# A Pool fill of a scratch tile beside the neighbour gathers of the attention stage

A Trainium2 kernel in raw Bass, reviewed for correctness before it was run.

## The reference

~~~python
import numpy as np
import jax
import jax.numpy as jnp
def _softmax(x, axis=-1):
    return jax.nn.softmax(x, axis=axis)
def _gelu(x):
    return jax.nn.gelu(x, approximate=True)
def _silu(x):
    return jax.nn.silu(x)
def _sigmoid(x):
    return jax.nn.sigmoid(x)
def _layernorm(x, axis=-1, eps=1e-05):
    m = jnp.mean(x, axis=axis, keepdims=True)
    v = jnp.var(x, axis=axis, keepdims=True)
    return (x - m) / jnp.sqrt(v + eps)
def _scatter_add(tgt, idx, src, axis=0):
    return tgt.at[idx].add(src)
def _segment_sum(src, seg, n):
    return jax.ops.segment_sum(src, seg, n)
kernel_name = 'mk_gnn_resnorm_d2_gnn_r8_ce1a88'
def setup_inputs(seed: int=0):
    np.random.seed(seed)
    _w = jnp.asarray
    def _rec_inputs():
        import jax
        import jax.numpy as jnp
        _gk = jax.random.key(seed)
        x = -0.0003713 + 1 * jax.random.normal(jax.random.fold_in(_gk, 1), (6250, 256), jnp.float32)
        _s = jax.random.randint(jax.random.fold_in(_gk, 2), (100000,), 0, 6250, jnp.int32)
        _d = jax.random.randint(jax.random.fold_in(_gk, 3), (100000,), 0, 6250, jnp.int32)
        _loop = jnp.arange(6250, dtype=jnp.int32)
        src = jnp.concatenate([_s, _d, _loop])
        dst = jnp.concatenate([_d, _s, _loop])
        _o = jnp.argsort(dst, stable=True)
        src = src[_o]
        dst = dst[_o]
        edge_attr_128 = -0.000128692 + 0.999872 * jax.random.normal(jax.random.fold_in(_gk, 12), (206250, 128), jnp.float32)
        edge_attr_64 = -5.3897e-05 + 0.999841 * jax.random.normal(jax.random.fold_in(_gk, 13), (206250, 64), jnp.float32)
        return (x, src, dst, edge_attr_128, edge_attr_64)
    x, src, dst, edge_attr_128, edge_attr_64 = _rec_inputs()
    def _L0_gnn_setup():
        import jax, jax.numpy as jnp
        import numpy as np
        N_NODES = 6250
        N_EDGES = 50000
        D_NODE = 256
        D_EDGE = 64
        LN_EPS = 1e-06
        def _layer_norm(x, scale, bias):
            mu = jnp.mean(x, axis=-1, keepdims=True)
            var = jnp.mean(jnp.square(x - mu), axis=-1, keepdims=True)
            return (x - mu) * jax.lax.rsqrt(var + LN_EPS) * scale + bias
        def _glorot(key, shape):
            fan_in, fan_out = shape
            std = jnp.sqrt(2.0 / (fan_in + fan_out))
            return std * jax.random.normal(key, shape, dtype=jnp.float32)
        def _relu_mlp_skip(x, Ws, bs):
            n = len(Ws)
            for i, (W, b) in enumerate(zip(Ws, bs)):
                y = x @ W + b
                if i < n - 1:
                    y = jax.nn.relu(y)
                x = x + y if y.shape[-1] == x.shape[-1] else y
            return x
        key = jax.random.key(seed)
        ks = jax.random.split(key, 10)
        inp = {'nodes': jax.random.normal(ks[0], (N_NODES, D_NODE), dtype=jnp.float32), 'edges': jax.random.normal(ks[1], (N_EDGES, D_EDGE), dtype=jnp.float32), 'senders': jax.random.randint(ks[2], (N_EDGES,), 0, N_NODES, dtype=jnp.int32), 'receivers': jax.random.randint(ks[3], (N_EDGES,), 0, N_NODES, dtype=jnp.int32), 'W_message': _glorot(ks[4], (D_NODE + D_EDGE, D_NODE)), 'mlp_W0': _glorot(ks[5], (D_NODE, D_NODE)), 'mlp_b0': jnp.zeros((D_NODE,), jnp.float32), 'mlp_W1': _glorot(ks[6], (D_NODE, D_NODE)), 'mlp_b1': jnp.zeros((D_NODE,), jnp.float32), 'mlp_W2': _glorot(ks[7], (D_NODE, D_NODE)), 'mlp_b2': jnp.zeros((D_NODE,), jnp.float32), 'ln_aggr_scale': jnp.ones((D_NODE,), jnp.float32), 'ln_aggr_bias': jnp.zeros((D_NODE,), jnp.float32), 'ln_out_scale': jnp.ones((D_NODE,), jnp.float32), 'ln_out_bias': jnp.zeros((D_NODE,), jnp.float32)}
        return inp
    _L0_gnn_all = _L0_gnn_setup()
    _L0_gnn_in = {k: v for k, v in _L0_gnn_all.items() if k in ('W_message', 'mlp_W0', 'mlp_b0', 'mlp_W1', 'mlp_b1', 'mlp_W2', 'mlp_b2', 'ln_aggr_scale', 'ln_aggr_bias', 'ln_out_scale', 'ln_out_bias')}
    del _L0_gnn_all
    def _L1_gnn_setup():
        import jax, jax.numpy as jnp
        import numpy as np
        SLOPE = 0.2
        N_NODES = 1250
        N_EDGES = 40000
        D_NODE = 256
        D_EDGE = 128
        D_HID = 256
        key = jax.random.key(seed)
        ks = jax.random.split(key, 10)
        node_features = jax.random.normal(ks[0], (N_NODES, D_NODE), dtype=jnp.float32)
        edge_features = jax.random.normal(ks[1], (N_EDGES, D_EDGE), dtype=jnp.float32)
        edge_index = jax.random.randint(ks[2], (2, N_EDGES), 0, N_NODES, dtype=jnp.int64)
        def lin(k, fan_in, fan_out):
            lim = 1.0 / np.sqrt(fan_in)
            kw, kb = jax.random.split(k)
            W = jax.random.uniform(kw, (fan_in, fan_out), minval=-lim, maxval=lim, dtype=jnp.float32)
            b = jax.random.uniform(kb, (fan_out,), minval=-lim, maxval=lim, dtype=jnp.float32)
            return (W, b)
        w_W, w_b = lin(ks[3], D_NODE, D_HID)
        ew_W, ew_b = lin(ks[4], D_EDGE, D_HID)
        a_W, a_b = lin(ks[5], 3 * D_HID, 1)
        return {'node_features': node_features, 'edge_features': edge_features, 'edge_index': edge_index, 'w_W': w_W, 'w_b': w_b, 'ew_W': ew_W, 'ew_b': ew_b, 'a_W': a_W, 'a_b': a_b}
    _L1_gnn_all = _L1_gnn_setup()
    _L1_gnn_in = {k: v for k, v in _L1_gnn_all.items() if k in ('w_W', 'w_b', 'ew_W', 'ew_b', 'a_W', 'a_b')}
    del _L1_gnn_all
    return {'x': x, 'src': src, 'dst': dst, 'edge_attr_128': edge_attr_128, 'edge_attr_64': edge_attr_64, 'L0_gnn_W_message': _L0_gnn_in['W_message'], 'L0_gnn_mlp_W0': _L0_gnn_in['mlp_W0'], 'L0_gnn_mlp_b0': _L0_gnn_in['mlp_b0'], 'L0_gnn_mlp_W1': _L0_gnn_in['mlp_W1'], 'L0_gnn_mlp_b1': _L0_gnn_in['mlp_b1'], 'L0_gnn_mlp_W2': _L0_gnn_in['mlp_W2'], 'L0_gnn_mlp_b2': _L0_gnn_in['mlp_b2'], 'L0_gnn_ln_aggr_scale': _L0_gnn_in['ln_aggr_scale'], 'L0_gnn_ln_aggr_bias': _L0_gnn_in['ln_aggr_bias'], 'L0_gnn_ln_out_scale': _L0_gnn_in['ln_out_scale'], 'L0_gnn_ln_out_bias': _L0_gnn_in['ln_out_bias'], 'L1_gnn_w_W': _L1_gnn_in['w_W'], 'L1_gnn_w_b': _L1_gnn_in['w_b'], 'L1_gnn_ew_W': _L1_gnn_in['ew_W'], 'L1_gnn_ew_b': _L1_gnn_in['ew_b'], 'L1_gnn_a_W': _L1_gnn_in['a_W'], 'L1_gnn_a_b': _L1_gnn_in['a_b']}
def reference(x, src, dst, edge_attr_128, edge_attr_64, L0_gnn_W_message, L0_gnn_mlp_W0, L0_gnn_mlp_b0, L0_gnn_mlp_W1, L0_gnn_mlp_b1, L0_gnn_mlp_W2, L0_gnn_mlp_b2, L0_gnn_ln_aggr_scale, L0_gnn_ln_aggr_bias, L0_gnn_ln_out_scale, L0_gnn_ln_out_bias, L1_gnn_w_W, L1_gnn_w_b, L1_gnn_ew_W, L1_gnn_ew_b, L1_gnn_a_W, L1_gnn_a_b):
    import jax
    import jax.numpy as jnp
    def _L0_gnn_ref(nodes, edges, senders, receivers, W_message, mlp_W0, mlp_b0, mlp_W1, mlp_b1, mlp_W2, mlp_b2, ln_aggr_scale, ln_aggr_bias, ln_out_scale, ln_out_bias):
        import jax, jax.numpy as jnp
        import numpy as np
        N_NODES = 6250
        N_EDGES = 50000
        D_NODE = 256
        D_EDGE = 64
        LN_EPS = 1e-06
        def _layer_norm(x, scale, bias):
            mu = jnp.mean(x, axis=-1, keepdims=True)
            var = jnp.mean(jnp.square(x - mu), axis=-1, keepdims=True)
            return (x - mu) * jax.lax.rsqrt(var + LN_EPS) * scale + bias
        def _glorot(key, shape):
            fan_in, fan_out = shape
            std = jnp.sqrt(2.0 / (fan_in + fan_out))
            return std * jax.random.normal(key, shape, dtype=jnp.float32)
        def _relu_mlp_skip(x, Ws, bs):
            n = len(Ws)
            for i, (W, b) in enumerate(zip(Ws, bs)):
                y = x @ W + b
                if i < n - 1:
                    y = jax.nn.relu(y)
                x = x + y if y.shape[-1] == x.shape[-1] else y
            return x
        total_nodes = nodes.shape[0]
        sender_features = nodes[senders]
        msg_in = jnp.concatenate([sender_features, edges], axis=-1)
        messages = msg_in @ W_message
        agg = jax.ops.segment_sum(messages, receivers, num_segments=total_nodes)
        h = _layer_norm(jax.nn.relu(agg) + nodes, ln_aggr_scale, ln_aggr_bias)
        nodes_out = _relu_mlp_skip(h, [mlp_W0, mlp_W1, mlp_W2], [mlp_b0, mlp_b1, mlp_b2])
        nodes_new = _layer_norm(nodes + nodes_out, ln_out_scale, ln_out_bias)
        return nodes_new
    def _L1_gnn_ref(node_features, edge_features, edge_index, w_W, w_b, ew_W, ew_b, a_W, a_b):
        import jax, jax.numpy as jnp
        import numpy as np
        SLOPE = 0.2
        N_NODES = 1250
        N_EDGES = 40000
        D_NODE = 256
        D_EDGE = 128
        D_HID = 256
        N = node_features.shape[0]
        lrelu = lambda x: jax.nn.leaky_relu(x, negative_slope=SLOPE)
        h = lrelu(node_features @ w_W + w_b)
        edge_h = lrelu(edge_features @ ew_W + ew_b)
        tgt = edge_index[0]
        nbr = edge_index[1]
        h_i = h[tgt]
        h_j = h[nbr]
        e_ij = jnp.concatenate([h_i, h_j, edge_h], axis=-1) @ a_W + a_b
        seg_max = jax.ops.segment_max(e_ij, tgt, num_segments=N)
        ex = jnp.exp(e_ij - seg_max[tgt])
        seg_sum = jax.ops.segment_sum(ex, tgt, num_segments=N)
        alpha = ex / seg_sum[tgt]
        msg = alpha * h_j
        out = jax.ops.segment_sum(msg, tgt, num_segments=N)
        return lrelu(out)
    edge_index = jnp.stack([src, dst])
    x = _layernorm(x + _L0_gnn_ref(x, edge_attr_64, src, dst, L0_gnn_W_message, L0_gnn_mlp_W0, L0_gnn_mlp_b0, L0_gnn_mlp_W1, L0_gnn_mlp_b1, L0_gnn_mlp_W2, L0_gnn_mlp_b2, L0_gnn_ln_aggr_scale, L0_gnn_ln_aggr_bias, L0_gnn_ln_out_scale, L0_gnn_ln_out_bias), axis=-1)
    x = _layernorm(x + _L1_gnn_ref(x, edge_attr_128, edge_index, L1_gnn_w_W, L1_gnn_w_b, L1_gnn_ew_W, L1_gnn_ew_b, L1_gnn_a_W, L1_gnn_a_b), axis=-1)
    return x
_drawn_inputs = setup_inputs
def setup_inputs(seed=0):
    import zlib
    import numpy as np
    out = dict(_drawn_inputs(seed))
    spreads = {'L0_gnn_mlp_b0': (0.0, 0.276),
     'L0_gnn_mlp_b1': (0.0, 0.342),
     'L0_gnn_mlp_b2': (0.0, 0.336),
     'L0_gnn_ln_aggr_scale': (1.0, 0.2),
     'L0_gnn_ln_aggr_bias': (0.0, 0.1),
     'L0_gnn_ln_out_scale': (1.0, 0.2),
     'L0_gnn_ln_out_bias': (0.0, 0.1)}
    factors = {'edge_attr_128': 6.929, 'L1_gnn_ew_W': 7.481, 'L1_gnn_ew_b': 37.354, 'L1_gnn_a_W': 5.187}
    for name, (base, spread) in spreads.items():
        noise = np.random.default_rng([zlib.crc32(name.encode()), seed]).standard_normal(out[name].shape)
        drawn = base * np.exp(spread * noise) if base else spread * noise
        out[name] = jnp.asarray(drawn.astype(out[name].dtype))
    for name, factor in factors.items():
        out[name] = (out[name] * factor).astype(out[name].dtype)
    return out
~~~

## The kernel before

This version passed the check below.

Parts that the change does not touch are left out, as marked.

~~~python
from contextlib import ExitStack
import concourse.bass as bass
from concourse import mybir
ALU = mybir.AluOpType
ACT = mybir.ActivationFunctionType
F32 = mybir.dt.float32
BF16 = mybir.dt.bfloat16
I32 = mybir.dt.int32
U32 = mybir.dt.uint32
U16 = mybir.dt.uint16
AX = mybir.AxisListType
P = 128
GROUPS = (7, 7, 7, 7, 6)
TURN = len(GROUPS)
CH = sum(GROUPS)
TOFF = tuple(sum(GROUPS[:u]) for u in range(TURN))
L = 16
U = 2
TILES = L * U
EB = 4
SUMS = (5, 5, 5, 4, 4, 4, 4, 4)
HR = 4
SA = sum(SUMS)
NB_SUMS = len(SUMS)
SLOPE = 0.2
LN_EPS = 1e-6
RES_EPS = 1e-5
MASKED = -1e38
WHOLE = 12582912.0
LOWEST = -1e37
# ... lines 31 to 39 left out
def build(nc, a, n_nodes, n_edges):
    z = sizes(n_nodes, n_edges)
    NT, NB, GP, RT, EP, NPM, NCH = (z[n] for n in ("tiles", "blocks", "gp", "rec_tiles", "passes", "most_passes", "chunks"))
    USED, NTA = z["used"], z["sum_tiles"]
    NH = NB + 1
    D = a["x"].shape[1]
    DE0 = a["edge64"].shape[2]
    W0 = D + DE0
    KC = D // P
    HW = D + 2
    NS = NT // L
    NCK = z["block_chunks"]
    LAST_ROWS = n_nodes - (NB - 1) * P
    RC = -(-(RT + P) // P)
    SPAN = RC * P * P
    DUMP = RT * P
    FAR = 4096.0
    DST = 1 << (NB * P - 1).bit_length()
    NBP = NB + NB % 2
# ... lines 59 to 61 left out
    EIGHT = 8
    assert NB < EIGHT * EIGHT and NS <= P
    AT_ONCE = P // (2 * EIGHT)
    PIECE = 512 // (AT_ONCE * EIGHT)
    PIECE_TILES = PIECE * L
    PIECES = [(g, min(PIECE, NS - g)) for g in range(0, NS, PIECE)]
    CELL_BANKS = 7
    nodetab = nc.dram_tensor("nodetab", [NH * P, HW], F32, kind="Internal").ap()
    C = -(-(NPM + 1) // P)
    tab_rows = nc.dram_tensor("tab_rows", [3, C * P], I32, kind="Internal").ap()
    base_rows = nc.dram_tensor("base_rows", [P, C * 2], BF16, kind="Internal").ap()
    x1_rows = nc.dram_tensor("x1_rows", [NH * P, D], F32, kind="Internal").ap()
    recs = nc.dram_tensor("recs", [2 * SPAN, 1], F32, kind="Internal").ap()
    with ExitStack() as top:
        def sb(name, shape, dt=F32, ctx=top):
            return ctx.enter_context(nc.sbuf_tensor(name, shape, dt))
        def sem(name, ctx=top):
            return ctx.enter_context(nc.semaphore(name))
# ... lines 80 to 85 left out
        def stage_sem(name):
            return nc.alloc_semaphore(name=name)
        pairs = [top.enter_context(nc.psum_tensor(f"bank{i}", [P, 1024], F32)) for i in range(4)]
# ... lines 89 to 151 left out
        with ExitStack() as ctx:
# ... lines 153 to 246 left out
            W_LOADS = 1 + 3 + 6 + 1 + KC * 5 + 1 + 3
            block = ctx.enter_context(nc.Block())
            @block.sync
            def _(sp):
# ... lines 251 to 284 left out
                sp.wait_ge(tables_in, 4 * 16)
            @block.gpsimd
            def _(pool):
                nc.gpsimd.iota(iota_i[:], pattern=[[1, P]], base=0, channel_multiplier=0).then_inc(iota_done, 1)
                nc.gpsimd.iota(lane_i[:], pattern=[[1, 1]], base=0, channel_multiplier=1).then_inc(iota_done, 1)
                nc.gpsimd.iota(gnum_i[:], pattern=[[1, GP]], base=0, channel_multiplier=GP).then_inc(iota_done, 1)
                nc.gpsimd.iota(gnum_ci[:], pattern=[[1, NCK + 1]], base=0, channel_multiplier=0).then_inc(iota_done, 1)
                nc.gpsimd.iota(pass_ni[:], pattern=[[1, C]], base=0, channel_multiplier=C).then_inc(iota_done, 1)
                nc.gpsimd.memset(blank[:], 0.0).then_inc(blank_ready, 1)
                nc.gpsimd.memset(r_all[:], 0.0).then_inc(blank_ready, 1)
                for b in range(2):
                    nc.gpsimd.memset(is_over[b][:], 0.0).then_inc(cleared, 1)
                nc.gpsimd.memset(cells[:], 0.0).then_inc(cleared, 1)
                pool.wait_ge(cand_ready, 1)
                nc.gpsimd.partition_all_reduce(best[:].rearrange("p a b -> p (a b)"), cand[:].rearrange("p a b -> p (a b)"),
                                               P, bass.bass_isa.ReduceOp.max).then_inc(best_ready, 1)
            @block.tensor
# ... lines 302 to 542 left out
        with ExitStack() as ctx:
# ... lines 544 to 556 left out
            HALF = (NBP + L) // 2
# ... lines 558 to 600 left out
            TR, ND, YT = banks[7][:, 0:(KC + 1) * P], banks[7][:, 0:D], banks[7][:, D:2 * D]
            TRI = banks[4][:, 0:N2]
            LOGITS = (banks[0], banks[1], banks[2], banks[3], banks[6])
            RING = [b for many in (5, 4, 5, 4, 5, 4, 5) for b in range(many)]
            assert len(RING) == TILES
            SINCE = [next(n for n in range(1, TILES + 1) if RING[(kk - n) % TILES] == RING[kk]) for kk in range(TILES)]
            def logits_of(kk):
                return LOGITS[RING[kk % TILES]][:, 0:D + 2]
            SORT, TURNED, S_PS = banks[4][:, 0:3 * N2], banks[4][0:N2, 3 * N2:3 * N2 + P], banks[5][:, 0:W0]
            assert 3 * N2 + P <= 512
            Y0, LOG0, SUM0 = TILES, max(n - kk for kk, n in enumerate(SINCE)), NB_SUMS
            STARTS = [sum(SUMS[:j]) for j in range(NB_SUMS)]
            BATCH = [j for j, n in enumerate(SUMS) for _ in range(n)]
            FIRST, LAST = 3, 30
            GATHER_AT = [11 + s * (TILES - 1) // SA for s in range(SA)]
            SUM_AT = [FIRST + s * (LAST - FIRST + 1) // SA for s in range(SA)]
# ... lines 617 to 625 left out
            def _(sp):
# ... lines 627 to 644 left out
                wait_alone(sp, (nx["tab_out"], n * 16 + 16))
            @block.gpsimd
            def _(pool):
                p_ = nc.gpsimd
                def write(p, u):
                    wait_alone(pool, (o["rows_ready"], p * U + (u + 1)), (o["at_ready"], p * U + (u + 1)), (rows_out, p * (U * 16) + u * 16))
# ... lines 651 to 800 left out
            def _(act):
                s = nc.scalar
                AHEAD = 3
# ... lines 804 to 821 left out
                SUM_KK = [SUM_AT[at] for at in STARTS]
# ... lines 823 to 916 left out
            def _(dve):
# ... lines 918 to 965 left out
                SLOT_TILES = TILES // 4
# ... lines 967 to 1017 left out
                NDV = 16
# ... lines 1019 to 1079 left out
                SUM_KK = [SUM_AT[s] for s in STARTS]
# ... lines 1081 to 1157 left out
                for kk in sorted(node):
                    node[kk](n)
        early.close()
        with ExitStack() as ctx:
            clear_after(ctx)
            hb = sb("hb_again", [P, L, NB], BF16, ctx)
            hf = sb("hf_again", [P, NB, L + 1], F32, ctx)
            keep = sb("keep_again", [P, NB, L + 1], BF16, ctx)
            upto = sb("upto_again", [P, NB, L + 1], F32, ctx)
            mine = sb("mine_again", [P, L, NB], F32, ctx)
            rank = sb("rank_again", [P, L], F32, ctx)
            slot = sb("slot_again", [P, L, P], F32, ctx)
            tagged = sb("tagged_again", [P, L, 2, NBP], F32, ctx)
            key_now = sb("key_now", [P, L], F32, ctx)
            out_rows = sb("rows_again", [P, P], F32, ctx)
            rel = sb("rel_again", [P, 1], F32, ctx)
            rem = sb("rem", [P, 1], F32, ctx)
            any_left = sb("any_left", [P, 1], F32, ctx)
            at_f = sb("at_f", [P, 1], F32, ctx)
            at_now = sb("at_again", [P, 1], I32, ctx)
            found = stage_sem("found")
            tri_ready = stage_sem("tri_again")
            step_done = stage_sem("step_again")
            slot_ready = stage_sem("slot_again_ready")
            sorted_ready = stage_sem("sorted_again_ready")
            rows_ready = stage_sem("rows_again_ready")
            place_step = stage_sem("place_step")
            sent = stage_sem("sent")
            again_out = stage_sem("again_out")
            block = ctx.enter_context(nc.Block())
            TRI, SORT = banks[6][:, 0:NB], banks[4][0:N2, 0:P]
            def redone(eng, group, again):
                n = eng.value_load(redo[0:1, 0:1], min_val=1, max_val=NS)
                with eng.Fori(0, n) as g:
                    lo = eng.value_load(q_start[0:1, bass.ds(g, 1)], min_val=0, max_val=NS * (L + 1))
                    hi = eng.value_load(q_end[0:1, bass.ds(g, 1)], min_val=1, max_val=NS * (L + 1))
                    group(g)
                    with eng.Fori(lo, hi) as q:
                        again(q)
            @block.vector
            def _(dve):
                v = nc.vector
                NG_STEPS = 8
                v.memset(tagged[:], 0.0)
                v.memset(keep[:, :, 1:L + 1], 1.0)
                v.memset(keep[:, :, 0:1], 0.0)
                def group(g):
                    count = [0]
                    def step(ins):
                        count[0] += 1
                        ins.then_inc(step_done, 1)
                        wait_alone(dve, (step_done, g * NG_STEPS + count[0]))
                    flat = "p b t -> p (b t)"
                    tiles = bass.ds(g * L, L)
                    step(v.tensor_tensor(hf[:, :, 1:L + 1], hi_f[:, tiles].unsqueeze(1).to_broadcast([P, NB, L]),
                                         iota_b[:, 0:NB].unsqueeze(2).to_broadcast([P, NB, L]), ALU.is_equal))
                    wait_alone(dve, (sorted_ready, q_now(g) + 1))
                    v.tensor_copy(hb[:], hf[:, :, 1:L + 1].rearrange("p b t -> p t b")).then_inc(found, 1)
                    wait_alone(dve, (tri_ready, g + 1))
                    step(v.tensor_copy(hf[:, :, 0], TRI))
                    step(v.tensor_tensor_scan(upto[:].rearrange(flat), keep[:].rearrange(flat), hf[:].rearrange(flat), 0.0,
                                              ALU.mult, ALU.add))
                    step(v.tensor_tensor(mine[:], upto[:, :, 1:L + 1].rearrange("p b t -> p t b"), hb[:], ALU.mult))
                    step(v.tensor_reduce(rank[:], mine[:], AX.X, ALU.add))
                    cells = [P, L, NB]
                    step(v.tensor_reduce(key_now[:], key[:, :, tiles].rearrange("p n t -> p t n"), AX.X, ALU.add))
                    step(v.tensor_tensor(tagged[:, :, 0, 0:NB], hb[:], key_now[:].unsqueeze(2).to_broadcast(cells), ALU.mult))
                    step(v.tensor_tensor(tagged[:, :, 1, 0:NB], hb[:], r_all[:, bass.ds(g * L + TILES, L)].unsqueeze(2).to_broadcast(cells),
                                         ALU.mult))
                    assert count[0] == NG_STEPS
                def q_now(g):
                    return dve.value_load(q_start[0:1, bass.ds(g, 1)], min_val=0, max_val=NS * (L + 1))
                def again(q):
                    wait_alone(dve, (sorted_ready, q + 1))
                    v.tensor_tensor(slot[:], iota_one[:].unsqueeze(1).to_broadcast([P, L, P]),
                                    rank[:].unsqueeze(2).to_broadcast([P, L, P]), ALU.is_equal).then_inc(slot_ready, 1)
                    wait_alone(dve, (slot_ready, q * 2 + 1))
                    v.tensor_scalar(rank[:], rank[:], -float(P), None, ALU.add).then_inc(slot_ready, 1)
                    wait_alone(dve, (slot_ready, q * 2 + 2))
                dve.sem_inc(sorted_ready, 1)
                dve.sem_inc(rows_ready, 1)
                redone(dve, group, again)
            @block.tensor
            def _(pe):
                mm = nc.tensor.matmul
                def group(g):
                    pe.wait_ge(found, g + 1)
                    for t in range(L):
                        ins = mm(TRI, below_bf[:], hb[:, t, :], start=(t == 0), stop=(t == L - 1))
                    ins.then_inc(tri_ready, 1)
                def again(q):
                    pe.wait_ge(slot_ready, q * 2 + 1)
                    pe.wait_ge(rows_ready, q + 1)
                    for t in range(L):
                        ins = mm(SORT, tagged[:, t, :, :].rearrange("p f b -> p (f b)"), slot[:, t, :], start=(t == 0),
                                 stop=(t == L - 1))
                    ins.then_inc(sorted_ready, 1)
                redone(pe, group, again)
            @block.scalar
            def _(act):
                s = nc.scalar
                def again(q):
                    act.wait_ge(sorted_ready, q + 2)
                    act.wait_ge(sent, q + 1)
                    s.copy(out_rows[0:N2, :], SORT).then_inc(rows_ready, 1)
                redone(act, lambda g: None, again)
            @block.gpsimd
            def _(pool):
                p = nc.gpsimd
                def group(g):
                    lo = pool.value_load(q_start[0:1, bass.ds(g, 1)], min_val=0, max_val=NS * (L + 1))
                    p.tensor_copy(rel[:], at_rel[:, bass.ds(g, 1)]).then_inc(place_step, 1)
                    p.tensor_copy(rem[:], left[:, bass.ds(g, 1)]).then_inc(place_step, 1)
                    wait_alone(pool, (place_step, g * 2 + lo * 6 + 2))
                def again(q, g):
                    def step(n, ins):
                        ins.then_inc(place_step, 1)
                        wait_alone(pool, (place_step, g * 2 + q * 6 + (2 + n)))
                    step(1, p.tensor_scalar(any_left[:], rem[:], 0.0, None, ALU.is_gt))
                    step(2, p.tensor_tensor(at_f[:], rel[:], any_left[:], ALU.mult))
                    step(3, p.tensor_tensor(at_f[:], at_f[:], dump[:], ALU.add))
                    step(4, p.tensor_scalar(rem[:], rem[:], -float(P), None, ALU.add))
                    step(5, p.tensor_scalar(rel[:], rel[:], float(P), None, ALU.add))
                    step(6, p.tensor_copy(at_now[:], at_f[:]))
                    wait_alone(pool, (rows_ready, q + 2))
                    pool.indirect_dma_start(out=recs, out_offset=bass.IndirectOffsetOnAxis(ap=at_now[0:N2, :].bitcast(U32), axis=0),
                                            in_=out_rows[0:N2, :], in_offset=None).then_inc(again_out, 16)
                    wait_alone(pool, (again_out, q * 16 + 16))
                    pool.sem_inc(sent, 1)
                pool.sem_inc(sent, 1)
                n = pool.value_load(redo[0:1, 0:1], min_val=1, max_val=NS)
                with pool.Fori(0, n) as g:
                    lo = pool.value_load(q_start[0:1, bass.ds(g, 1)], min_val=0, max_val=NS * (L + 1))
                    hi = pool.value_load(q_end[0:1, bass.ds(g, 1)], min_val=1, max_val=NS * (L + 1))
                    group(g)
                    with pool.Fori(lo, hi) as q:
                        again(q, g)
        mid.close()
        with ExitStack() as ctx:
            code_i = sb("code_i", [P, RC * P], I32, ctx)
            lane_f = sb("lane_f", [P, RC * P], F32, ctx)
            nbr_all = sb("nbr_all", [P, RC * P], I32, ctx)
            r_at = sb("r_at", [P, RC * P], F32, ctx)
            staged = sb("staged", [P, 2, RC, P], F32, ctx)
            nbr = sb("nbr", [P, CH, HW], F32, ctx)
            nbr_idx = [sb(f"nbr_idx{u}", [P, GROUPS[u]], I32, ctx) for u in range(TURN)]
            logit = [sb(f"logit{u}", [P, GROUPS[u]], F32, ctx) for u in range(TURN)]
            off = sb("off", [P, CH, P], BF16, ctx)
            iota_bf = sb("iota_bf", [P, P], BF16, ctx)
            w = sb("w", [P, CH, P], F32, ctx)
            m_diag = [sb(f"m_diag{u}", [P, P], F32, ctx) for u in range(2)]
            m_old = sb("m_old", [P, 1], F32, ctx)
            p_here = sb("p_here", [P, 1], F32, ctx)
            best = [sb(f"best{u}", [P, 1], F32, ctx) for u in range(TURN)]
            m_new = [sb(f"m_new{u}", [P, 1], F32, ctx) for u in range(TURN)]
            m_rest = [sb(f"m_rest{u}", [P, 1], F32, ctx) for u in range(TURN)]
            decay = [sb(f"decay{u}", [P, 1], F32, ctx) for u in range(TURN)]
            o_cur = sb("o_cur", [P, HW], F32, ctx)
            inv = sb("inv", [P, 1], F32, ctx)
            y_cur = sb("y_cur", [P, D], F32, ctx)
            x1_cur = sb("x1_cur", [P, D], F32, ctx)
            stats = sb("stats_f", [P, 6], F32, ctx)
            mv = sb("mv_f", [P, 2], F32, ctx)
            std = sb("std_f", [P, 1], F32, ctx)
            rstd = sb("rstd_f", [P, 1], F32, ctx)
            eps = sb("eps_f", [P, 1], F32, ctx)
            out_cur = sb("out_cur", [P, D], F32, ctx)
            T_PS, M_PS, O_PS = pairs[0:2], banks[4:6], banks[6:8]
            PIECE = min(4, RC)
            recs_in = [[sem(f"recs_in{n}{k}", ctx) for k in range(2)] for n in range(2)]
            split = sem("split", ctx)
            decoded = sem("decoded", ctx)
            flipped = sem("flipped", ctx)
            CHUNKS = [(0, 0, PIECE), (1, 0, PIECE)] + [(n, c, min(4, RC - c)) for n in range(2) for c in range(PIECE, RC, 4)]
            idx_in = [sem(f"idx_in{u}", ctx) for u in range(TURN)]
            nbr_in = [sem(f"nbr_in{u}", ctx) for u in range(TURN)]
            def sems(name):
                return [sem(f"{name}{u}", ctx) for u in range(TURN)]
            summed = sems("weighted")
            logit_ready = sems("lg_ready")
            x_ready = sems("x_ready")
            turned = sems("turned")
            max_steps = sems("max_steps")
            m_row = sems("m_row")
            decay_ready = sems("decay_ready")
            below_ready = sems("below_ready")
            w_ready = sems("w_ready")
            added = sems("added")
            begun = sem("begun", ctx)
            bent = sem("bent_f", ctx)
            x1_in = sem("x1_in", ctx)
            x1_used = sem("x1_used", ctx)
            var_ready = sem("var_ready", ctx)
            std_ready = sem("std_ready", ctx)
            res_ready = sem("res_ready", ctx)
            tail_out = sem("tail_out", ctx)
            rows_done = sem("rows_done", ctx)
            block = ctx.enter_context(nc.Block())
            BEST, NEW, REST, DIAG = (4, 1), (4, 2), (4, 3), (4, 4)
            def back(i, u, n):
                return (i, u - n) if u >= n else (i - 1, u - n + TURN)
            def wait_group(eng, sems, i, u, n=0, step=(1, 1)):
                i, u = back(i, u, n)
                eng.wait_ge(sems[u], i * step[0] + step[1])
            def count_of(eng):
                return eng.value_load(c_turns[0:1, 0:1], min_val=2, max_val=NCK)
            def turns(eng, step):
                n = count_of(eng)
                last = eng.value_load(c_turns[0:1, 1:2], min_val=1, max_val=NCK)
                for u in range(TURN):
                    step(0, u, first=min(u, 2), ends=0)
                with passes_of(eng, 1, n) as i:
                    for u in range(TURN):
                        step(i, u, first=2, ends=0)
                for u in range(2):
                    step(last, TURN + u, first=2, ends=u + 1)
                return last
            def block_of(eng, i):
                return eng.value_load(c_block[0:1, bass.ds(i, 1)], min_val=0, max_val=NB)
            def tile_of(eng, i):
                return eng.value_load(c_tile[0:1, bass.ds(i, 1)], min_val=0, max_val=RT)
            def group(u):
                return slice(TOFF[u], TOFF[u] + GROUPS[u])
            @block.sync
            def _(sp):
                for k, (c0, c1) in enumerate(((0, PIECE), (PIECE, RC))):
                    for n in range(2):
                        whole = recs[n * SPAN:(n + 1) * SPAN, :].rearrange("(c p w) o -> p c (w o)", p=P, w=P)
                        sp.dma_start(staged[:, n, c0:c1, :], whole[:, c0:c1, :]).then_inc(recs_in[n][k], 16)
                sp.wait_ge(decoded, 1)
                n = count_of(sp)
                last = sp.value_load(c_turns[0:1, 1:2], min_val=1, max_val=NCK)
                def load_idx(i):
                    t = tile_of(sp, i)
                    for u in range(TURN):
                        wait_alone(sp, (nbr_in[u], i * (GROUPS[u] * 16)))
                        sp.dma_start(nbr_idx[u][:], nbr_all[:, bass.ds(t + TOFF[u], GROUPS[u])]).then_inc(idx_in[u], 16)
                def load_x1(i):
                    d = block_of(sp, i)
                    if not isinstance(i, int):
                        wait_alone(sp, (x1_used, i))
                    sp.dma_start(x1_cur[:], x1_rows[bass.ds(d * P, P), :]).then_inc(x1_in, 16)
                def store(i):
                    d = sp.value_load(c_block[0:1, bass.ds(i, 1)], min_val=0, max_val=NB - 1)
                    tail = sp.value_load(c_tail[0:1, bass.ds(i, 1)], min_val=0, max_val=n_nodes - (P - LAST_ROWS))
                    wait_alone(sp, (res_ready, i + 1), (rows_done, i * 16))
                    if LAST_ROWS < P:
                        sp.dma_start(a["out"][bass.ds(tail, P - LAST_ROWS), :], out_cur[LAST_ROWS:P, :]).then_inc(tail_out, 16)
                        wait_alone(sp, (tail_out, i * 16 + 16))
                    sp.dma_start(a["out"][bass.ds(d * P, LAST_ROWS), :], out_cur[0:LAST_ROWS, :]).then_inc(rows_done, 16)
                load_idx(1)
                load_x1(0)
                with passes_of(sp, 1, n) as i:
                    load_idx(i + 1)
                    load_x1(i)
                    store(i - 1)
                store(last)
                wait_alone(sp, (rows_done, n * 16))
                for u in range(TURN):
                    wait_alone(sp, (idx_in[u], n * 16 + 16))
            @block.gpsimd
            def _(pool):
                n = count_of(pool)
                with passes_of(pool, 0, n) as i:
                    for u in range(TURN):
                        for k in range(GROUPS[u]):
                            wait_alone(pool, (idx_in[u], i * 16 + 16), (summed[u], i))
                            pool.indirect_dma_start(
                                out=nbr[:, TOFF[u] + k, :], out_offset=None, in_=nodetab,
                                in_offset=bass.IndirectOffsetOnAxis(ap=nbr_idx[u][:, k:k + 1].bitcast(U32), axis=0),
                            ).then_inc(nbr_in[u], 16)
            @block.tensor
            def _(pe):
                mm = nc.tensor.matmul
                def row(i, u):
                    wait_group(pe, max_steps, i, u, step=DIAG)
                    mm(M_PS[u % 2][:, 0:P], ones[:], m_diag[u % 2][:], start=True, stop=True).then_inc(m_row[u], 1)
                def turn(i, u, first):
                    wait_group(pe, x_ready, i, u)
                    if first >= 2:
                        wait_group(pe, max_steps, i, u, 2 if u else 1, BEST)
                    for k in range(GROUPS[u]):
                        ins = nc.tensor.transpose(T_PS[u % 2][:, k * P:(k + 1) * P], w[:, TOFF[u] + k, :], ident[:])
                    ins.then_inc(turned[u], 1)
                def weigh(i, u, first):
                    wait_group(pe, w_ready, i, u)
                    if first >= 2:
                        wait_group(pe, added, i, u, 2 if u else 1)
                    for k in range(GROUPS[u]):
                        ins = mm(O_PS[u % 2][:, 0:HW], w[:, TOFF[u] + k, :], nbr[:, TOFF[u] + k, :], start=(k == 0),
                                 stop=(k == GROUPS[u] - 1))
                    ins.then_inc(summed[u], 1)
                def step(i, u, first, ends):
                    if first >= 1 and ends < 2:
                        row(*back(i, u, 1))
                    if not ends:
                        turn(i, u, 2 if not isinstance(i, int) else u)
                    if first >= 1 and ends < 2:
                        bi, bu = back(i, u, 1)
                        weigh(bi, bu, 2 if not isinstance(i, int) else bu)
                for j, (n, c, many) in enumerate(CHUNKS):
                    pe.wait_ge(recs_in[n][0 if c == 0 else 1], 16)
                    if j >= 8:
                        pe.wait_ge(split, j - 7)
                    for k in range(many):
                        ins = nc.tensor.transpose(banks[j % 8][:, k * P:(k + 1) * P], staged[:, n, c + k, :], ident[:])
                    ins.then_inc(flipped, 1)
                pe.wait_ge(split, len(CHUNKS))
                turns(pe, step)
            @block.scalar
            def _(act):
                s = nc.scalar
                def place_logits(i, u):
                    wait_group(act, logit_ready, i, u)
                    act.wait_ge(summed[u], i)
                    for k in range(GROUPS[u]):
                        ins = s.activation(w[:, TOFF[u] + k, :], off[:, TOFF[u] + k, :], ACT.Identity,
                                           bias=logit[u][:, k:k + 1])
                    ins.then_inc(x_ready[u], 1)
                def decays(i, u):
                    wait_group(act, max_steps, i, u, step=NEW)
                    former = m_new[u - 1] if u else m_old
                    s.activation(decay[u][:], m_new[u][:], ACT.Exp, scale=-1.0, bias=former[:, 0:1]).then_inc(decay_ready[u], 1)
                def weights(i, u):
                    wait_group(act, below_ready, i, u)
                    s.activation(w[:, group(u), :], w[:, group(u), :], ACT.Exp).then_inc(w_ready[u], 1)
                def deviation(i):
                    act.wait_ge(var_ready, i + 1)
                    s.activation(std[:], mv[:, 1:2], ACT.Sqrt, bias=eps[:, 0:1]).then_inc(std_ready, 1)
                def step(i, u, first, ends):
                    if not ends:
                        place_logits(i, u)
                    if first >= 1 and ends < 2:
                        decays(*back(i, u, 1))
                        weights(*back(i, u, 1))
                    if u == 3 and not isinstance(i, int):
                        deviation(i - 1)
                last = turns(act, step)
                deviation(last)
            @block.vector
            def _(dve):
                v = nc.vector
                v.memset(m_new[TURN - 1][:], LOWEST)
                v.memset(o_cur[:], 0.0)
                v.memset(eps[:], RES_EPS)
                v.tensor_copy(iota_bf[:], iota_one[:])
                for j, (n, c, many) in enumerate(CHUNKS):
                    dve.wait_ge(flipped, j + 1)
                    v.tensor_copy((code_i, r_at)[n][:, c * P:(c + many) * P], banks[j % 8][:, 0:many * P]).then_inc(split, 1)
                    if j == 0:
                        dve.wait_ge(split, 1)
                        for u in range(TURN):
                            v.tensor_scalar(nbr_idx[u][:], code_i[:, group(u)], DST - 1, None, ALU.bitwise_and).then_inc(idx_in[u], 16)
                dve.wait_ge(split, len(CHUNKS))
                v.tensor_scalar(nbr_all[:], code_i[:], DST - 1, None, ALU.bitwise_and).then_inc(decoded, 1)
                dve.wait_ge(decoded, 1)
                v.tensor_scalar(code_i[:], code_i[:], DST.bit_length() - 1, None, ALU.logical_shift_right).then_inc(decoded, 1)
                dve.wait_ge(decoded, 2)
                v.tensor_copy(lane_f[:], code_i[:]).then_inc(decoded, 1)
                dve.wait_ge(decoded, 3)
                def begin(i):
                    if isinstance(i, int):
                        go, low, d = c_go[:, i:i + 1], c_low[:, i:i + 1], i
                    else:
                        d = block_of(dve, i)
                        go, low = c_go[:, bass.ds(i, 1)], c_low[:, bass.ds(i, 1)]
                    v.scalar_tensor_tensor(m_old[:], m_new[TURN - 1][:], go, low, ALU.mult, ALU.add).then_inc(begun, 1)
                    v.tensor_copy(p_here[:], p_all[:, bass.ds(d, 1)]).then_inc(begun, 1)
                    wait_alone(dve, (begun, i * 2 + 2))
                def mask(i, u, t):
                    dve.wait_ge(x_ready[u], i)
                    for k in range(GROUPS[u]):
                        v.tensor_scalar(off[:, TOFF[u] + k, :], iota_bf[:], lane_f[:, bass.ds(t + (TOFF[u] + k), 1)], MASKED,
                                        ALU.not_equal, ALU.mult)
                def logits(i, u, t):
                    dve.wait_ge(nbr_in[u], (i + 1) * (GROUPS[u] * 16))
                    v.tensor_tensor(logit[u][:], r_at[:, bass.ds(t + TOFF[u], GROUPS[u])],
                                    nbr[:, group(u), D], ALU.add).then_inc(logit_ready[u], 1)
                def maximum(i, u):
                    wait_group(dve, turned, i, u)
                    v.tensor_reduce(best[u][:], T_PS[u % 2][:, 0:GROUPS[u] * P], AX.X, ALU.max).then_inc(max_steps[u], 1)
                    wait_group(dve, max_steps, i, u, step=BEST)
                    former = m_new[u - 1] if u else m_old
                    v.scalar_tensor_tensor(m_new[u][:], best[u][:], p_here[:, 0:1], former[:], ALU.add,
                                           ALU.max).then_inc(max_steps[u], 1)
                    wait_group(dve, max_steps, i, u, step=NEW)
                    v.tensor_tensor(m_rest[u][:], m_new[u][:], p_here[:], ALU.subtract).then_inc(max_steps[u], 1)
                    wait_group(dve, max_steps, i, u, step=REST)
                    v.tensor_scalar(m_diag[u % 2][:], ident[:], m_rest[u][:, 0:1], None, ALU.mult).then_inc(max_steps[u], 1)
                def below(i, u):
                    wait_group(dve, m_row, i, u)
                    here = w[:, group(u), :]
                    v.tensor_tensor(here, here, M_PS[u % 2][:, 0:P].unsqueeze(1).to_broadcast([P, GROUPS[u], P]),
                                    ALU.subtract).then_inc(below_ready[u], 1)
                def add(i, u, first):
                    wait_group(dve, summed, i, u)
                    wait_group(dve, decay_ready, i, u)
                    if first:
                        wait_group(dve, added, i, u, 1)
                    v.scalar_tensor_tensor(o_cur[:], o_cur[:], decay[u][:, 0:1], O_PS[u % 2][:, 0:HW], ALU.mult,
                                           ALU.add).then_inc(added[u], 1)
                NBENT = 7
                def bend_step(i, n, ins):
                    ins.then_inc(bent, 1)
                    wait_alone(dve, (bent, i * NBENT + n))
                def scale(i):
                    wait_group(dve, added, i, TURN - 1)
                    bend_step(i, 1, v.tensor_scalar(inv[:], o_cur[:, D + 1:D + 2], 1e-30, None, ALU.max))
                    bend_step(i, 2, v.reciprocal(inv[:], inv[:]))
                    bend_step(i, 3, v.tensor_scalar(y_cur[:], o_cur[:, 0:D], inv[:, 0:1], None, ALU.mult))
                def bend(i):
                    bend_step(i, 4, v.scalar_tensor_tensor(y_cur[:], y_cur[:], SLOPE, y_cur[:], ALU.mult, ALU.max))
                    wait_alone(dve, (x1_in, i * 16 + 16))
                    v.tensor_tensor(y_cur[:], y_cur[:], x1_cur[:], ALU.add).then_inc(x1_used, 1)
                    wait_alone(dve, (x1_used, i + 1))
                    bend_step(i, 5, v.bn_stats(stats[:], y_cur[:]))
                    bend_step(i, 6, v.bn_aggr(mv[:], stats[:]))
# ... lines 1575 to 1638 left out
def kernel(**inputs):
# ... lines 1640 to 1645 left out
    a = {k: nc.dram_tensor(f"in_{k}", v.shape, mybir.dt.from_np(v.dtype), kind="ExternalInput").ap()
         for k, v in arrays.items()}
    a["out"] = nc.dram_tensor("out", inputs["x"].shape, F32, kind="ExternalOutput").ap()
# ... lines 1649 to 1652 left out
~~~

## The change

The last stage gathers neighbour rows from `nodetab` with many indirect DMAs issued from Pool, one per 128 edges. The change allocates a small fp32 tile, `apart`, and has Pool clear it after each gather, so that consecutive gathers are issued a little apart. The tile carries no data, and the gather, its semaphores and every consumer of `nbr` stay as they were.

~~~diff
--- before.py
+++ after.py
@@ -1299,8 +1299,9 @@
             nbr_all = sb("nbr_all", [P, RC * P], I32, ctx)
             r_at = sb("r_at", [P, RC * P], F32, ctx)
             staged = sb("staged", [P, 2, RC, P], F32, ctx)
             nbr = sb("nbr", [P, CH, HW], F32, ctx)
+            apart = sb("apart_f", [P, P], F32, ctx)
             nbr_idx = [sb(f"nbr_idx{u}", [P, GROUPS[u]], I32, ctx) for u in range(TURN)]
             logit = [sb(f"logit{u}", [P, GROUPS[u]], F32, ctx) for u in range(TURN)]
             off = sb("off", [P, CH, P], BF16, ctx)
             iota_bf = sb("iota_bf", [P, P], BF16, ctx)
@@ -1425,8 +1426,9 @@
                             pool.indirect_dma_start(
                                 out=nbr[:, TOFF[u] + k, :], out_offset=None, in_=nodetab,
                                 in_offset=bass.IndirectOffsetOnAxis(ap=nbr_idx[u][:, k:k + 1].bitcast(U32), axis=0),
                             ).then_inc(nbr_in[u], 16)
+                            nc.gpsimd.memset(apart[:], 0.0)
             @block.tensor
             def _(pe):
                 mm = nc.tensor.matmul
                 def row(i, u):
~~~

## The check

The check is the build for the chip, then a run in the instruction-level simulator with its race detector on. The run must end, and the outputs must be finite and agree with the reference within bounds. The ways it can end:

A. it passes
B. a data race: two accesses to the same memory (SBUF, PSUM or DRAM) that nothing orders, a PSUM bank conflict among them
C. a semaphore race: a wait that different increments can meet, or an increment or clear that is not ordered with a wait and can change what the wait sees
D. deadlock or hang: instructions wait on each other for ever, whether the build finds the cycle, the simulator stops, or the run times out
E. NaN or inf turns up in an output or on the way
F. wrong values: finite, but they differ from the reference by more than the check allows
G. a read of memory that was never written or still holds another tile's data, or an access out of bounds
H. the build refuses the kernel: no space, an operand or instruction that the hardware rules do not allow, or a check of the builder such as low-precision accumulation
I. the chip stops the program with an error

## The review, before the run

The edit adds one SBUF tensor of 128 × 4 = 512 bytes per partition and one Pool `memset` per gather. With `GROUPS = (7, 7, 7, 7, 6)` that is 34 fills per trip of `passes_of(pool, 0, n)`, all to the same bytes.

**Who touches `apart`.** Only Pool writes it and nothing reads it. No DMA names it: the gather's source is `nodetab`, its index is `nbr_idx[u][:, k:k + 1]` and its destination is `nbr[:, TOFF[u] + k, :]`. A cross-engine conflict on this tile is therefore impossible inside the stage.

**Write after write on Pool (the least trusted place).** Fill k+1 follows fill k with no semaphore for the fill itself. Within a group the line `wait_alone(pool, (idx_in[u], i * 16 + 16), (summed[u], i))` is already met for k > 0, so it adds no order.

Both fills cover the same 128 partitions. By the Trainium skill's "GPSIMD Engine Reference", core k serves partitions 16k to 16k+15 of every instruction and starts the next after finishing its own share. The hazard named there is reading what another core wrote; here each byte is rewritten by its own core, with the same 0.0.

The remaining risk is a detector that demands a semaphore even for this. The old code gives some cause for doubt. It waits on `decoded` before the in-place shift of `code_i`, a same-engine write after read. It also fills `keep` in two disjoint pieces. Neither proves that program order on one queue is insufficient for two writes.

**Memory reuse across stages.** `apart` lies in space that `early` and `mid` may have released, and it shifts the tensors allocated after `nbr` by 512 bytes. The new tensors already depend on the ends of the earlier blocks, and the previous stage waits for its scatters with `wait_alone(pool, (again_out, q * 16 + 16))`. No new kind of overlap arises.

**Space.** With RC at 28, the large visible tensors take about 57 KB for four decoded arrays, 29 KB for `staged`, 35 KB for `nbr`, 9 KB for `off` and 17 KB for `w`. With the small ones this is about 154 KB, plus what `top` holds. Another 0.5 KB should fit in about 208 KB, though the `top` allocations are not all visible.

**Counts.** The fill has no `then_inc`. `nbr_in[u]` still gains 7·16 = 112 per trip, or 96 for the last group. That matches `dve.wait_ge(nbr_in[u], (i + 1) * (GROUPS[u] * 16))` and SP's `i * (GROUPS[u] * 16)`. `idx_in[u]` starts at 16 from DVE and gains 16 for each of n loads, which meets the final `n * 16 + 16`. Adding the fill after the DMA leaves each `then_inc` on its DMA.

**Deadlock.** The fill waits for nothing. Pool only arrives later at the next gather, and the consumers wait on semaphores, so no cycle is added.

**Buffers in flight.** `nbr` is overwritten only after `summed[u] >= i`. `nbr_idx[u]` is reloaded only after all gathers of its group have landed. Delaying Pool weakens neither.

**Operand rules.** This is an ordinary fp32 Pool memset of a [128, 128] SBUF tile, the same form as the `blank` and `r_all` fills in the first stage. PSUM is not involved.

**Values and NaN.** No arithmetic or data path changes, and the tile is never read. Contention with Vector over the shared SBUF ports is only a matter of time.

**Names.** `apart_f` follows `stats_f` and `mv_f`, so a clash with a hidden name is unlikely.

Chances: A 0.64, B 0.26, C 0.02, D 0.02, E 0.01, F 0.01, G 0.01, H 0.02, I 0.01.

Forecast: A.

## The result

The version failed with a data race.

~~~text
RaceCondition: Single-core race (core 0)
WRITE(apart_f) without proper synchronization with prior op WRITE(apart_f) which is Pool instruction #1922, but this WRITE is only synchronized with Pool instructions through #1920.
Prior Instruction I-3882 :  PL Memset out=[dt.float32@apart_f_set:[[128, 128], [1, 128]]] mode=Const constant=0 
Current Instruction I-3889 :  PL Memset out=[dt.float32@apart_f_set:[[128, 128], [1, 128]]] mode=Const constant=0 
~~~

## The repair

A later version passed the same check. Against the failing version:

~~~diff
--- before.py
+++ after.py
@@ -1294,19 +1294,19 @@
                         again(q, g)
         mid.close()
         with ExitStack() as ctx:
             code_i = sb("code_i", [P, RC * P], I32, ctx)
             lane_f = sb("lane_f", [P, RC * P], F32, ctx)
             nbr_all = sb("nbr_all", [P, RC * P], I32, ctx)
             r_at = sb("r_at", [P, RC * P], F32, ctx)
             staged = sb("staged", [P, 2, RC, P], F32, ctx)
             nbr = sb("nbr", [P, CH, HW], F32, ctx)
-            apart = sb("apart_f", [P, P], F32, ctx)
+            apart = sb("apart_f", [P, CH, 2], F32, ctx)
             nbr_idx = [sb(f"nbr_idx{u}", [P, GROUPS[u]], I32, ctx) for u in range(TURN)]
             logit = [sb(f"logit{u}", [P, GROUPS[u]], F32, ctx) for u in range(TURN)]
             off = sb("off", [P, CH, P], BF16, ctx)
             iota_bf = sb("iota_bf", [P, P], BF16, ctx)
             w = sb("w", [P, CH, P], F32, ctx)
             m_diag = [sb(f"m_diag{u}", [P, P], F32, ctx) for u in range(2)]
             m_old = sb("m_old", [P, 1], F32, ctx)
             p_here = sb("p_here", [P, 1], F32, ctx)
             best = [sb(f"best{u}", [P, 1], F32, ctx) for u in range(TURN)]
@@ -1339,18 +1339,19 @@
             x_ready = sems("x_ready")
             turned = sems("turned")
             max_steps = sems("max_steps")
             m_row = sems("m_row")
             decay_ready = sems("decay_ready")
             below_ready = sems("below_ready")
             w_ready = sems("w_ready")
             added = sems("added")
             begun = sem("begun", ctx)
+            set_apart = sem("set_apart", ctx)
             bent = sem("bent_f", ctx)
             x1_in = sem("x1_in", ctx)
             x1_used = sem("x1_used", ctx)
             var_ready = sem("var_ready", ctx)
             std_ready = sem("std_ready", ctx)
             res_ready = sem("res_ready", ctx)
             tail_out = sem("tail_out", ctx)
             rows_done = sem("rows_done", ctx)
             block = ctx.enter_context(nc.Block())
@@ -1415,25 +1416,27 @@
                 store(last)
                 wait_alone(sp, (rows_done, n * 16))
                 for u in range(TURN):
                     wait_alone(sp, (idx_in[u], n * 16 + 16))
             @block.gpsimd
             def _(pool):
                 n = count_of(pool)
                 with passes_of(pool, 0, n) as i:
                     for u in range(TURN):
+                        wait_alone(pool, (idx_in[u], i * 16 + 16), (summed[u], i), (set_apart, i * TURN + u))
                         for k in range(GROUPS[u]):
-                            wait_alone(pool, (idx_in[u], i * 16 + 16), (summed[u], i))
                             pool.indirect_dma_start(
                                 out=nbr[:, TOFF[u] + k, :], out_offset=None, in_=nodetab,
                                 in_offset=bass.IndirectOffsetOnAxis(ap=nbr_idx[u][:, k:k + 1].bitcast(U32), axis=0),
                             ).then_inc(nbr_in[u], 16)
-                            nc.gpsimd.memset(apart[:], 0.0)
+                            nc.gpsimd.memset(apart[:, TOFF[u] + k, 0:1], 0.0)
+                            ins = nc.gpsimd.memset(apart[:, TOFF[u] + k, 1:2], 0.0)
+                        ins.then_inc(set_apart, 1)
             @block.tensor
             def _(pe):
                 mm = nc.tensor.matmul
                 def row(i, u):
                     wait_group(pe, max_steps, i, u, step=DIAG)
                     mm(M_PS[u % 2][:, 0:P], ones[:], m_diag[u % 2][:], start=True, stop=True).then_inc(m_row[u], 1)
                 def turn(i, u, first):
                     wait_group(pe, x_ready, i, u)
                     if first >= 2:
~~~

## Which parts matter

Each of these was run through the same check:

- only the part of the repair at lines 1303 to 1303 (from `apart = sb("apart_f", [P, P], F32, ctx)`) of the failing version: failed with a data race, as before
- only the part of the repair at lines 1348 to 1348 (from `bent = sem("bent_f", ctx)`) of the failing version: failed with a data race, as before
- the repair without its part at lines 1303 to 1303 (from `apart = sb("apart_f", [P, P], F32, ctx)`) of the failing version: was refused by the build ("IndexError: too many indices for AP: access pattern is 2-dimensional, but 3 were indexed /   line 1654, in kernel: build(nc, a, n_nodes, n_edges) /   line 1420, in build: @block.gpsimd")
- the repair without its part at lines 1424 to 1425 (from `for k in range(GROUPS[u]):`) of the failing version: failed with a data race, as before
- the repair without its part at lines 1430 to 1430 (from `nc.gpsimd.memset(apart[:], 0.0)`) of the failing version: failed with a data race, as before

## Why

**The fault.** The line `nc.gpsimd.memset(apart[:], 0.0)` stands inside the loop over `k`. The loops over `u` and `k` are Python loops, so they lay down 34 fills per pass of their body. Every fill writes all of `apart`, and none carries a `then_inc`. No wait anywhere can therefore be met by the completion of a fill.

The one Pool wait in that loop is `wait_alone(pool, (idx_in[u], i * 16 + 16), (summed[u], i))`. `idx_in[u]` is raised by DVE and by SP's index loads. `summed[u]` is raised by TensorE. Neither says that the preceding fill has finished, so two successive fills write the same 512 bytes per partition with only queue order between them.

**The message.** It names two writes of the full tile, each printed as `[[128, 128], [1, 128]]` and both on Pool. The earlier is Pool instruction #1922. The later is synchronized with Pool only through #1920, so the earlier fill lies beyond what it is known to follow. The ids I-3882 and I-3889 differ, so these are two separate fills of the built program and not one fill met again a trip later. Which `u` and `k` they belong to, and what covers Pool through #1920, the message does not say.

**What removes it.** Two parts act together:

- The fills become `apart[:, TOFF[u] + k, 0:1]` and `apart[:, TOFF[u] + k, 1:2]`. `TOFF[u] + k` runs through 0 to 33 once per trip, so no two fills of one trip share a byte. The run that left these fills out also left out the increment of `set_apart`, which is in the same part; the race stayed, and by the code whole-tile fills still overlapped inside a group.
- The last fill of each group raises `set_apart`, and Pool waits for `(set_apart, i * TURN + u)` before group `u` of trip `i`. Exactly `i * TURN + u` groups precede that point, so the wait covers the previous group's last fill. The fill of the same columns one trip earlier lies further back still. With the wait left out the race stayed. By the code, the writes then left unordered are those to the same column in successive trips.

The new shape `[P, CH, 2]` is needed for the three indices: without it the build refused the kernel with an `IndexError`. Alone it changes nothing, since `apart[:]` still covers the whole tile. Declaring `set_apart` alone changes nothing either. The repair without that declaration was not run, but the other lines use the name.

The repair truly orders the writes that still share bytes, those of successive trips; it does not hide them from the detector.

**What has nothing to do with the race.** By reading, two details are not needed. One is filling two columns per gather instead of one. The other is hoisting the `idx_in` and `summed` waits out of the `k` loop, since their targets do not depend on `k`. Neither was run apart from the rest.

**Not settled.** Keeping the whole-tile fill, giving each one an increment and waiting for it before the next should also pass; not run. It would make Pool wait for every fill.

## On a chip

No harm to the result is to be expected on a chip: every fill writes the same 0.0, and nothing in the code shown reads `apart`. The Trainium skill's "GPSIMD Engine Reference" adds that each Q7 core works through its own 16 partitions one instruction after another, so here the checker alone objects. No chip run is shown.

## The review in hindsight

The review named the right place and gave B 0.26, but forecast A. The step that went wrong is to rest the forecast on "here each byte is rewritten by its own core, with the same 0.0". That is an argument about harm on the chip, while the check asks whether two accesses to the same memory are ordered. The forecast leaned towards a detector that accepts queue order between two Pool writes, though the review named the opposite as the remaining risk.

The code gave the evidence. The "Counts" paragraph records "The fill has no `then_inc`" for the counts, where it is right, but it also means that no wait is met by a fill, and no later compute instruction of Pool in that loop carries an increment either. The review had also found that the `k > 0` waits add no order.

It then set aside the `decoded` wait, which orders a write after a read on one engine, with "Neither proves that program order on one queue is insufficient for two writes". In the earlier Pool code, `again` waits on `place_step` after every step, and the two copies in `group` with no wait between them write different tiles, `rel` and `rem`. The passing kernel's visible Pool code thus rewrites a tile only after a wait.

The checks on space, counts, deadlock and data flow met no contradiction.

## What to carry to other kernels

When an instruction is added only for delay or spacing, treat its output as a real buffer: under this race detector, two Pool writes to the same bytes with only queue order between them were refused, even with equal values and no reader. An instruction without an increment meets no wait itself; in the repair the other fills of a group rest on the increment of its last one. So find every later write to its bytes and check what orders it. Disjoint outputs remove the overlap inside a trip, but the writes of the next trip of the loop must still be ordered; here the repair failed without the wait, and it failed without the disjoint fills and their increment.
